# A change to a kernel

A Trainium2 kernel in raw Bass. Each change is traced through the code before it is run; then its result is given, and at the end why.

## The inputs

From the reference program:

~~~python
kernel_name = 'mk_gnn_resnorm_d1_gnn_r8_349c8b'
_drawn_inputs = setup_inputs
def setup_inputs(seed: int=0):
    np.random.seed(seed)
    _w = jnp.asarray
    def _rec_inputs():
        import jax
        import jax.numpy as jnp
        _gk = jax.random.key(seed)
        x = -0.0005121 + 1.001 * jax.random.normal(jax.random.fold_in(_gk, 1), (12500, 32), jnp.float32)
        src = jax.random.randint(jax.random.fold_in(_gk, 2), (200000,), 0, 12500, jnp.int32)
        dst = jax.random.randint(jax.random.fold_in(_gk, 3), (200000,), 0, 12500, jnp.int32)
        _o = jnp.argsort(dst, stable=True)
        src = src[_o]
        dst = dst[_o]
        edge_attr_4 = 0.000398945 + 1.00003 * jax.random.normal(jax.random.fold_in(_gk, 11), (200000, 4), jnp.float32)
        return (x, src, dst, edge_attr_4)
    x, src, dst, edge_attr_4 = _rec_inputs()
    def _L0_gnn_setup():
        import jax, jax.numpy as jnp
        import numpy as np
        N_NODES = 12500
        N_EDGES = 200000
        IN_DIM = 32
        HID = 64
        OUT_DIM = 32
        EDGE_DIM = 4
        key = jax.random.key(seed)
        ks = jax.random.split(key, 12)
        x = jax.random.normal(ks[0], (N_NODES, IN_DIM), dtype=jnp.float32)
        edge_index = jax.random.randint(ks[1], (2, N_EDGES), 0, N_NODES, dtype=jnp.int32)
        edge_attr = jax.random.normal(ks[2], (N_EDGES, EDGE_DIM), dtype=jnp.float32)
        def lin(k, fan_in, fan_out):
            kw, kb = jax.random.split(k)
            bound = 1.0 / np.sqrt(fan_in)
            W = jax.random.uniform(kw, (fan_in, fan_out), minval=-bound, maxval=bound, dtype=jnp.float32)
            b = jax.random.uniform(kb, (fan_out,), minval=-bound, maxval=bound, dtype=jnp.float32)
            return (W, b)
        W1, b1 = lin(ks[3], 2 * IN_DIM, HID)
        W2, b2 = lin(ks[4], HID, 2 * HID)
        W3, b3 = lin(ks[5], 2 * HID, HID)
        W4, b4 = lin(ks[6], HID, OUT_DIM)
        return {'x': x, 'edge_index': edge_index, 'edge_attr': edge_attr, 'W1': W1, 'b1': b1, 'W2': W2, 'b2': b2, 'W3': W3, 'b3': b3, 'W4': W4, 'b4': b4}
    _L0_gnn_all = _L0_gnn_setup()
    _L0_gnn_in = {k: v for k, v in _L0_gnn_all.items() if k in ('W1', 'b1', 'W2', 'b2', 'W3', 'b3', 'W4', 'b4')}
    del _L0_gnn_all
    return {'x': x, 'src': src, 'dst': dst, 'edge_attr_4': edge_attr_4, 'L0_gnn_W1': _L0_gnn_in['W1'], 'L0_gnn_b1': _L0_gnn_in['b1'], 'L0_gnn_W2': _L0_gnn_in['W2'], 'L0_gnn_b2': _L0_gnn_in['b2'], 'L0_gnn_W3': _L0_gnn_in['W3'], 'L0_gnn_b3': _L0_gnn_in['b3'], 'L0_gnn_W4': _L0_gnn_in['W4'], 'L0_gnn_b4': _L0_gnn_in['b4']}
def setup_inputs(seed=0):
    import zlib
    import numpy as np
    out = dict(_drawn_inputs(seed))
    spreads = {}
    factors = {'L0_gnn_W1': 2.815, 'L0_gnn_b1': 8.0, 'L0_gnn_b2': 5.433, 'L0_gnn_b3': 2.688}
    for name, (base, spread) in spreads.items():
        noise = np.random.default_rng([zlib.crc32(name.encode()), seed]).standard_normal(out[name].shape)
        drawn = base * np.exp(spread * noise) if base else spread * noise
        out[name] = jnp.asarray(drawn.astype(out[name].dtype))
    for name, factor in factors.items():
        out[name] = (out[name] * factor).astype(out[name].dtype)
    return out
~~~

## The kernel

This version passes the check below. Parts that the changes do not touch are left out, as marked.

~~~python
import concourse.bass as bass
from concourse import mybir
from contextlib import ExitStack
F32 = mybir.dt.float32
BF16 = mybir.dt.bfloat16
I32 = mybir.dt.int32
ALU = mybir.AluOpType
ACT = mybir.ActivationFunctionType
AX = mybir.AxisListType
N, E = 12500, 200000
D, H1, H2, H3 = 32, 64, 128, 64
O = 32
P = 128
EPS = 1e-5
T = P
J = 4
GE = J * T
G = -(-E // GE)
TILES = G * J
FULL = E // T
HALF = E - FULL * T
BLK = TILES // P
REST = TILES - BLK * P
# ... lines 24 to 36 stand in the diff
    with ctx:
        def sb(name, shape, dt):
# ... lines 39 to 79 stand in the diff
        x_nat = sb("x_nat", [NP, NC * D], F32)
# ... lines 81 to 91 stand in the diff
        h1 = sb("h1", [P, 2, GE], F32)
        h2 = sb("h2", [H2, 2, GE], F32)
        h3 = sb("h3", [P, 2, J, H3 + 1], F32)
        def last(v):
# ... lines 96 to 110 stand in the diff
        p_xc = ps[0:2 * D, 1, :]
        p_h1 = ps[:, 2, :]
        p_h2 = ps[:, 3, :]
# ... lines 114 to 144 stand in the diff
        def rows_of(v):
            return (v[0:BLK * P * T].rearrange("(b p e) -> p b e", p=P, e=T),
                    v[BLK * P * T:FULL * T].rearrange("(p e) -> p e", e=T))
        def end_of_pass(eng, off):
            eng.sem_inc(s_arrive, 1)
            eng.wait_ge(s_open, off + WIN)
        def normalise(pool, n):
# ... lines 152 to 159 stand in the diff
            act.wait_ge(s_var, n + 1)
            nc.scalar.activation(std[:, c0:c0 + w], var[:, c0:c0 + w], ACT.Sqrt, bias=eps[:, 0:1],
                                 scale=1.0 / O).then_inc(s_std, 1)
        def variance(dve, n):
            c0, w = CHUNKS[n]
            dve.wait_ge(s_sq, n + 1)
            nc.vector.tensor_reduce(var[:, c0:c0 + w], zq[:, c0:c0 + w, :], AX.X, ALU.add).then_inc(s_var, 1)
        def inverse(dve, n):
            c0, w = CHUNKS[n]
            dve.wait_ge(s_std, n + 1)
# ... lines 170 to 185 stand in the diff
            sp.dma_start(w1sub[D:2 * D, :], W1[D:2 * D, :]).then_inc(s_w, 16)
            sp.dma_start(w2s[0:H1, :], W2).then_inc(s_w, 16)
# ... lines 188 to 214 stand in the diff
                if not (isinstance(g, int) and g < R):
                    sp.wait_ge(s_px, g - R + 1)
                col = g if isinstance(g, int) else bass.ds(g, 1)
                col = base_i[0:1, g:g + 1] if isinstance(g, int) else base_i[0:1, col]
# ... lines 219 to 225 stand in the diff
                with sp.Fori(1, LOOPS) as i:
                    for u in range(R):
                        load(i * R + u, u)
                for g in range(LOOPS * R, G):
                    load(g, g % R)
                sp.wait_ge(s_acc, G)
                sp.wait_ge(s_arrive, 4)
                for s in per_pass:
                    sp.sem_clear(s)
# ... lines 235 to 307 stand in the diff
                return isinstance(g, int) and g < n
            def relu1(g, v):
                act.wait_ge(s_l1, g + 1)
                if not static_below(g, 2):
                    act.wait_ge(s_l2, g - 1)
                nc.scalar.activation(h1[0:H1, v, :], p_h1[0:H1, :], ACT.Relu, bias=b1s[:, 0:1]).then_inc(s_r1, 1)
            def relu2(g, v):
                act.wait_ge(s_l2, g + 1)
                if not static_below(g, 2):
                    act.wait_ge(s_l3, g - 1)
                nc.scalar.activation(h2[:, v, :], p_h2, ACT.Relu, bias=b2s[:, 0:1]).then_inc(s_r2, 1)
            def relu3(g, v):
                act.wait_ge(s_l3, g + 1)
# ... lines 321 to 324 left out
            def step(s, u, last=False):
                first = isinstance(s, int) and s == 0
                if not first:
                    relu2(s - 1, (u - 1) % 2)
                if not last:
                    relu1(s, u % 2)
                if not first:
                    relu3(s - 1, (u - 1) % 2)
            with act.Fori(0, end, WIN) as off:
# ... lines 334 to 337 left out
                        step(i * R + u, u)
                for s in range(LOOPS * R, G + 1):
                    step(s, s % R, last=s == G)
# ... lines 341 to 347 stand in the diff
            root(act, len(CHUNKS) - 1)
# ... lines 349 to 385 stand in the diff
                for j in range(J):
                    nc.tensor.transpose(p_xc[0:D, j * T:(j + 1) * T], xj[:, u, j, :], ident)
                nc.tensor.matmul(p_xc[D:2 * D, :], xwin[:, u, :], pick[:, v, :], start=True, stop=True).then_inc(s_px, 1)
            def layer1(g, v):
                pe.wait_ge(s_xc, g + 1)
                if not static_below(g, 1):
                    pe.wait_ge(s_r1, g)
                nc.tensor.matmul(p_h1, w1cat[:, :], xcat[:, v, :], start=True, stop=True).then_inc(s_l1, 1)
# ... lines 394 to 398 left out
            def layer3(g, v):
# ... lines 400 to 402 left out
                for j in range(J):
                    part = p_h3[:, j * H3:(j + 1) * H3]
                    nc.tensor.matmul(part, ones3[:, :], b3m[:, :], start=True, stop=False)
                    last = nc.tensor.matmul(part, h2[:, v, j * T:(j + 1) * T], w3s[:, :], start=False, stop=True)
                last.then_inc(s_l3, 1)
            def sum_window(g, v):
                pe.wait_ge(s_r3, g + 1)
                pe.wait_ge(s_oh, g + 1)
                if not static_below(g, 1):
                    pe.wait_ge(s_acc, g)
# ... lines 413 to 422 stand in the diff
                    layer2(s - 1, (u - 1) % 2)
# ... lines 424 to 441 stand in the diff
                    last = nc.tensor.matmul(ps[0:NP, n, c * (O + 1):(c + 1) * (O + 1)],
                                            sums[:, c0 + c:N:NC], w4s[:, :], start=True, stop=True)
                last.then_inc(s_fin, 1)
# ... lines 445 to 490 stand in the diff
            link(nc.vector.tensor_copy(b3p[:, 1, :], b3r[:, 0, :]))
            link(nc.vector.tensor_tensor(b3p[:, 2, :], b3r[:, 0, :], b3p[:, 1, :], ALU.subtract))
            link(nc.vector.tensor_scalar(b3r[:, 0, :], b3p[:, 0, :], cst[0:3, C_MASK:C_MASK + 1], None, ALU.mult))
            link(nc.vector.scalar_tensor_tensor(b3r[:, 1, :], b3p[:, 1, :], cst[0:3, C_MASK + 1:C_MASK + 2], b3r[:, 0, :],
# ... lines 495 to 527 stand in the diff
            def build_pick(g, v):
                dve.wait_ge(s_pd, g + 1)
                if not static_below(g, 2):
                    dve.wait_ge(s_px, g - 1)
                nc.vector.tensor_scalar(pick[:, v, :], p_dst, neg_base[0:K3, at(g)], node_off[0:K3, 0:1], ALU.add,
                                        ALU.is_equal).then_inc(s_pick, 1)
            def copy_x(g, v):
                dve.wait_ge(s_px, g + 1)
                if not static_below(g, 2):
                    dve.wait_ge(s_l1, g - 1)
                nc.vector.tensor_copy(xcat[0:2 * D, v, :], p_xc).then_inc(s_xc, 1)
            def add_sums(g):
                dve.wait_ge(s_agg, g + 1)
# ... lines 541 to 547 stand in the diff
                    dve.wait_ge(s_agg, g - 1)
                nc.vector.tensor_tensor(onehot[:, v, :, :], p_iota.rearrange("p (j w) -> p j w", j=J),
                                        dst_rel[:, at(g), :].rearrange("p a j -> p (a j)").unsqueeze(2)
                                        .to_broadcast([P, J, WIN]), ALU.is_equal).then_inc(s_oh, 1)
            def step(s, u):
# ... lines 553 to 560 stand in the diff
                    build_onehot(s, u % 2)
                if not static or s + 1 < G:
                    build_pick(s + 1, (u + 1) % 2)
            with dve.Fori(0, end, WIN) as off:
# ... lines 565 to 572 left out
                dve.wait_ge(s_acc, G)
                nc.vector.tensor_scalar(base_f[:, :], base_f[:, :], float(WIN), float(N), ALU.add, ALU.min).then_inc(s_acc, 1)
                dve.wait_ge(s_acc, G + 1)
                nc.vector.tensor_copy(base_i[:, :], base_f[:, :]).then_inc(s_acc, 1)
                nc.vector.tensor_scalar(node_off[:, :], node_off[:, :], float(WIN), None, ALU.add).then_inc(s_acc, 1)
# ... lines 578 to 603 stand in the diff
def kernel(**inputs):
    import numpy as _np
# ... lines 606 to 614 left out
    c = _np.zeros((P, C_END), _np.float32)
    c[:, C_ID:C_ID + P] = _np.eye(P)
# ... lines 617 to 624 stand in the diff
    build(nc, *args)
    r = _run(nc, [arrays], core_ids=[0])
    return r.results[0]["out_0"]
~~~

## The check

Each version is built for the chip and then run in the instruction-level simulator with its race detector on. The run must end, and the outputs must be finite and agree with the reference within bounds. A version can fail by a data race, a semaphore race, a deadlock, NaN or inf, wrong values, a read of memory that it has not written, or a refusal by the build. The simulator fills memory that was never written with NaN and refuses most reads of bytes that still belong to an earlier tile. The race detector takes semaphore waits and drains, with what follows from them, as order. Queue order serves between TensorE's matmuls and transposes, except in the row-tile case below; on another engine it does not order a compute instruction's write after an earlier compute instruction's read, whatever the distance. It also counts as data races, when nothing orders them, two engines on one PSUM bank and 32-partition quadrant, reads included; two matmuls from different row tiles of one tiling mode into one bank and quadrant; and two Pool instructions in which different Q7 cores both read or both write the same 16 partitions, the cores being counted from each operand's start partition. A wait on an engine's compute instruction covers its earlier compute instructions. Most reads of SBUF or PSUM bytes last written under another tensor's name are refused, padding included.

## Change 1, to the kernel above

~~~diff
--- before.py
+++ after.py
@@ -24,13 +24,14 @@
 WIN = P // 3
 K3 = 3 * WIN
 NPAD = N + WIN
-R = 4
+R = 6
 LOOPS = (G - R) // R
 NP = 125
 NC = N // NP
 CH = 15
 CHUNKS = [(c, min(CH, NC - c)) for c in range(0, NC, CH)]
-C_ID, C_IOTA, C_PMOD, C_MASK, C_DIG, C_END = 0, P, P + J * WIN, P + J * WIN + 1, P + J * WIN + 4, P + J * WIN + 4 + K3
+XH = 2
+C_ID, C_IOTA, C_PMOD, C_MASK, C_END = 0, P, P + J * WIN, P + J * WIN + 1, P + J * WIN + 4
 def build(nc, x, src, dst, W1, b1, W2, b2, W3, b3, W4, b4, consts, out):
     assert HALF * 2 == T and FULL == TILES - 2 and NP * NC == N
     ctx = ExitStack()
@@ -39,41 +40,40 @@
             return ctx.enter_context(nc.sbuf_tensor(name, shape, dt))
         def sem(name):
             return ctx.enter_context(nc.semaphore(name))
+        assert N < 2 ** 16
         x_parts = nc.dram_tensor("x_parts", (3, NPAD, D), BF16, kind="Internal").ap()
-        dst_digits = nc.dram_tensor("dst_digits", (2, TILES * T), BF16, kind="Internal").ap()
+        dst_parts = nc.dram_tensor("dst_parts", (2, TILES * T), BF16, kind="Internal").ap()
         cst = sb("cst", [P, C_END], F32)
         ident = cst[:, C_ID:C_ID + P]
-        digit_w = sb("digit_w", [2, K3], BF16)
+        ones2 = sb("ones2", [2, K3], BF16)
+        zero = sb("zero", [P, 1], F32)
         ones3 = sb("ones3", [3, P], BF16)
         node_off = sb("node_off", [P, 1], F32)
         w1cat = sb("w1cat", [P, P], F32)
         w1sub = sb("w1sub", [2 * D, H1], F32)
         w2s = sb("w2s", [P, H2], F32)
         w3s = sb("w3s", [H2, H3], F32)
-        w4s = sb("w4s", [H3 + 1, O + 1], F32)
+        w4s = sb("w4s", [P, O + 1], F32)
+        w4mean = sb("w4mean", [H3 + 1, 1], F32)
         b1s = sb("b1s", [H1, 1], F32)
         b2s = sb("b2s", [H2, 1], F32)
         b3s = sb("b3s", [3, H3], F32)
         b3r = sb("b3r", [3, 2, H3], F32)
         b3p = sb("b3p", [3, 3, H3], BF16)
         b3m = sb("b3m", [3, H3], BF16)
-        src_i = sb("src_i", [P, BLK + 1, T], I32)
-        dst_i = sb("dst_i", [P, BLK + 1, T], I32)
+        edge_i = sb("edge_i", [P, 2, BLK + 1, T], I32)
+        src_i, dst_i = edge_i[:, 0, :, :], edge_i[:, 1, :, :]
         edge_f = sb("edge_f", [P, 2, BLK + 1, T], F32)
         src_f, dst_f = edge_f[:, 0, :, :], edge_f[:, 1, :, :]
-        dig_i = sb("dig_i", [P, 2, BLK + 1, T], I32)
-        dig_b = sb("dig_b", [P, 2, BLK + 1, T], BF16)
+        dst_b = sb("dst_b", [P, 2, BLK + 1, T], BF16)
         tile_min = sb("tile_min", [P, BLK + 1], F32)
-        tile_max = sb("tile_max", [P, BLK + 1], F32)
-        diag = sb("diag", [P, 2, BLK + 1, T], F32)
-        diag_min, diag_max = diag[:, 0, :, :], diag[:, 1, :, :]
+        diag = sb("diag", [P, BLK + 1, T], F32)
         ones = sb("ones", [P, P], F32)
         src_t = sb("src_t", [P, TILES], I32)
-        dst_t = sb("dst_t", [P, TILES], F32)
-        dst_rel = dst_t[:, :].rearrange("p (g j) -> p g j", j=J)
+        dst_rel = sb("dst_rel", [P, G, J], F32)
         neg_base = sb("neg_base", [P, G], F32)
-        span = sb("span", [P, G], F32)
-        widest = sb("widest", [P, 1], F32)
+        farthest = sb("farthest", [P, 1], F32)
+        widest = sb("widest", [1, 1], F32)
         passes_end = sb("passes_end", [1, 1], I32)
         base_f = sb("base_f", [1, G], F32)
         base_i = sb("base_i", [1, G], I32)
@@ -81,11 +81,11 @@
         x_res = sb("x_res", [NP, NC * D], F32)
         x_p = sb("x_p", [NP, 3, NC * D], BF16)
         zpad = sb("zpad", [WIN, 3, D], BF16)
-        sums = sb("sums", [H3 + 1, NPAD], F32)
+        sums = sb("sums", [P, NPAD], F32)
         idx = sb("idx", [P, R, J], I32)
         xj = sb("xj", [P, R, J, D], F32)
         xwin = sb("xwin", [K3, R, D], BF16)
-        dig = sb("dig", [2, R, GE], BF16)
+        dstw = sb("dstw", [2, R, GE], BF16)
         pick = sb("pick", [K3, 2, GE], BF16)
         onehot = sb("onehot", [P, 2, J, WIN], F32)
         xcat = sb("xcat", [P, 2, GE], F32)
@@ -96,15 +96,14 @@
             return v[:, 0:NC * O].rearrange("p (c f) -> p c f", f=O)
         cnt = sb("cnt", [NP, NC], F32)
         rcnt = sb("rcnt", [NP, NC], F32)
-        z = last(x_res[:, :])
+        xc = last(x_res[:, :])
         zc = last(edge_f[0:NP, :, :, :].rearrange("p a b e -> p (a b e)"))
-        zq = last(dig_i[0:NP, :, :, :].rearrange("p a b e -> p (a b e)").bitcast(F32))
-        mean = sb("mean", [NP, NC], F32)
+        zq = last(edge_i[0:NP, :, :, :].rearrange("p a b e -> p (a b e)").bitcast(F32))
+        xmean = sb("xmean", [NP, NC], F32)
         var = sb("var", [NP, NC], F32)
         std = sb("std", [NP, NC], F32)
         rstd = sb("rstd", [NP, NC], F32)
         eps = sb("eps", [NP, 1], F32)
-        y = last(diag[0:NP, :, :, :].rearrange("p a b e -> p (a b e)"))
         ps = ctx.enter_context(nc.psum_tensor("ps", [P, 8, 512], F32))
         psf = ps[:, :, :].rearrange("p b n -> p (b n)")
         p_dst = ps[0:K3, 0, :]
@@ -114,31 +113,36 @@
         p_h3 = ps[:, 4, 0:J * H3]
         p_agg = ps[0:H3 + 1, 5, 0:WIN]
         p_iota = ps[:, 6, 0:J * WIN]
-        s_src, s_dst, s_cst = sem("src_in"), sem("dst_in"), sem("cst_in")
+        p_lo, p_hi = psf[:, 0:TILES], psf[:, 2048:2048 + TILES]
+        p_far = ps[0:1, 0, 0:P]
+        s_first, s_src, s_dst, s_cst = sem("first_indices_in"), sem("src_in"), sem("dst_in"), sem("cst_in")
         s_x, s_w = sem("x_in"), sem("weights_in")
         s_srcf, s_dstf = sem("src_as_float"), sem("dst_as_float")
-        s_srcT, s_dstT, s_dstTc, s_idx = sem("src_transposed"), sem("dst_transposed"), sem("dst_columns"), sem("indices")
-        s_diag, s_minb, s_maxb, s_base = sem("diagonals"), sem("tile_min_spread"), sem("tile_max_spread"), sem("bases")
-        s_digi, s_digb, s_digst = sem("digits_int"), sem("digits_bf16"), sem("digits_stored")
-        s_hi, s_mid, s_parts, s_xpst = sem("x_hi"), sem("x_mid"), sem("x_parts_ready"), sem("x_parts_stored")
-        s_res1, s_res2 = sem("x_minus_hi"), sem("x_minus_hi_mid")
-        s_wz = sem("zero_rows_set")
-        s_set, s_w4z = sem("constants_set"), sem("w4_zeroed")
+        s_srcT, s_dstT, s_idx = sem("src_transposed"), sem("dst_transposed"), sem("indices")
+        s_diag, s_minb, s_far, s_farT = sem("diagonals"), sem("minima_spread"), sem("farthest"), sem("farthest_as_row")
+        s_base = sem("bases")
+        s_dhi, s_dlo, s_dst_st = sem("dst_part0"), sem("dst_part1"), sem("dst_parts_stored")
+        s_hi, s_mid, s_lo, s_xst = sem("x_part0"), sem("x_part1"), sem("x_part2"), sem("x_parts_stored")
+        s_res = sem("x_minus_part0")
+        s_ones, s_zero, s_wz, s_set, s_w4z = (sem("ones_set"), sem("zero_set"), sem("zero_rows_set"), sem("pads_set"),
+                                              sem("w4_zeroed"))
+        s_sum0, s_ready = sem("sums_zeroed"), sem("weights_ready")
         s_vc = sem("vector_chain")
-        s_fin, s_rc, s_z, s_zc, s_sq, s_var, s_std, s_rstd, s_y, s_out = (
-            sem("final_product"), sem("z_free"), sem("z_ready"), sem("z_centred"), sem("z_squared"), sem("var_ready"),
-            sem("std_ready"), sem("rstd_ready"), sem("y_ready"), sem("out_stored"))
+        s_fin, s_z, s_sq, s_var, s_std, s_rstd, s_y, s_out = (
+            sem("final_product"), sem("z_ready"), sem("z_squared"), sem("var_ready"), sem("std_ready"),
+            sem("rstd_ready"), sem("y_ready"), sem("out_stored"))
         s_gath = [sem(f"gathered{u}") for u in range(R)]
         s_xwin = [sem(f"window_in{u}") for u in range(R)]
-        s_dig = [sem(f"digits_in{u}") for u in range(R)]
+        s_dwin = [sem(f"dst_row_in{u}") for u in range(R)]
         s_pd, s_px, s_l1, s_l2, s_l3, s_agg = (sem("dst_spread"), sem("x_in_psum"), sem("layer1"), sem("layer2"),
                                                sem("layer3"), sem("window_summed"))
         s_stage = sem("indices_staged")
+        s_stage0 = sem("first_pair_staged")
         s_begun = sem("gathers_begun")
         s_pick, s_oh, s_xc, s_acc = sem("pick_built"), sem("onehot_built"), sem("x_copied"), sem("sums_added")
         s_r1, s_r2, s_r3 = sem("relu1"), sem("relu2"), sem("relu3")
         s_arrive = sem("pass_arrived")
-        per_pass = [*s_gath, *s_xwin, *s_dig, s_pd, s_px, s_l1, s_l2, s_l3, s_agg, s_stage, s_begun, s_pick, s_oh, s_xc, s_acc,
+        per_pass = [*s_gath, *s_xwin, *s_dwin, s_pd, s_px, s_l1, s_l2, s_l3, s_agg, s_stage, s_stage0, s_begun, s_pick, s_oh, s_xc, s_acc,
                     s_r1, s_r2, s_r3, s_arrive]
         s_open = sem("pass_open")
         block = ctx.enter_context(nc.Block())
@@ -152,8 +156,7 @@
             c0, w = CHUNKS[n]
             at = slice(c0, c0 + w)
             pool.wait_ge(s_rstd, n + 1)
-            pool.wait_ge(s_zc, n + 1)
-            nc.gpsimd.tensor_tensor(y[:, at, :], zc[:, at, :], rstd[:, at].unsqueeze(2).to_broadcast([NP, w, O]),
+            nc.gpsimd.tensor_tensor(zc[:, at, :], zc[:, at, :], rstd[:, at].unsqueeze(2).to_broadcast([NP, w, O]),
                                     ALU.mult).then_inc(s_y, 1)
         def root(act, n):
             c0, w = CHUNKS[n]
@@ -170,16 +173,17 @@
             nc.vector.reciprocal(rstd[:, c0:c0 + w], std[:, c0:c0 + w]).then_inc(s_rstd, 1)
         @block.sync
         def _(sp):
-            for v, t, s in ((src, src_i, s_src), (dst, dst_i, s_dst)):
+            def load_edges(v, t, s):
                 full, rest = rows_of(v)
-                half = v[FULL * T:E].rearrange("(a e) -> a e", a=1)
                 sp.dma_start(t[:, 0:BLK, :], full).then_inc(s, 16)
                 sp.dma_start(t[0:REST - 2, BLK, :], rest).then_inc(s, 16)
-                for k in (REST - 2, REST - 1):
-                    for h in (0, HALF):
-                        sp.dma_start(t[k:k + 1, BLK, h:h + HALF], half).then_inc(s, 16)
-                if v is src:
-                    sp.dma_start(cst[:, :], consts).then_inc(s_cst, 16)
+                for h in (0, HALF):
+                    sp.dma_start(t[REST - 2:REST, BLK, h:h + HALF],
+                                 v[FULL * T:E].unsqueeze(0).to_broadcast([2, HALF])).then_inc(s, 16)
+            with nc.allow_non_contiguous_dma("four-byte runs, of two groups only"):
+                sp.dma_start(idx[:, 0:2, :], src[0:2 * GE].rearrange("(g j e) -> e g j", j=J, e=T)).then_inc(s_first, 16)
+            load_edges(dst, dst_i, s_dst)
+            load_edges(src, src_i, s_src)
             sp.wait_ge(s_wz, 1)
             sp.dma_start(w1cat[0:D, 0:H1], W1[D:2 * D, :]).then_inc(s_w, 16)
             sp.dma_start(w1cat[D:2 * D, 0:H1], W1[0:D, :]).then_inc(s_w, 16)
@@ -188,27 +192,25 @@
             sp.dma_start(w3s[:, :], W3).then_inc(s_w, 16)
             sp.dma_start(b1s[:, :], b1.rearrange("(n a) -> n a", a=1)).then_inc(s_w, 16)
             sp.dma_start(b2s[:, :], b2.rearrange("(n a) -> n a", a=1)).then_inc(s_w, 16)
-            for k in range(3):
-                sp.dma_start(b3s[k:k + 1, :], b3.rearrange("(a n) -> a n", a=1)).then_inc(s_w, 16)
+            sp.dma_start(b3s[:, :], b3.unsqueeze(0).to_broadcast([3, H3])).then_inc(s_w, 16)
             sp.wait_ge(s_w4z, 2)
             sp.dma_start(w4s[0:H3, 0:O], W4).then_inc(s_w, 16)
             sp.dma_start(w4s[H3:H3 + 1, 0:O], b4.rearrange("(a n) -> a n", a=1)).then_inc(s_w, 16)
-            sp.wait_ge(s_digb, 4)
-            for d in range(2):
-                row = dst_digits[d, :]
+            sp.wait_ge(s_dhi, 2)
+            sp.wait_ge(s_dlo, 2)
+            for k in range(2):
+                row = dst_parts[k, :]
                 sp.dma_start(row[0:BLK * P * T].rearrange("(b p e) -> p b e", p=P, e=T),
-                             dig_b[:, d, 0:BLK, :]).then_inc(s_digst, 16)
+                             dst_b[:, k, 0:BLK, :]).then_inc(s_dst_st, 16)
                 sp.dma_start(row[BLK * P * T:TILES * T].rearrange("(p e) -> p e", e=T),
-                             dig_b[0:REST, d, BLK, :]).then_inc(s_digst, 16)
-            sp.wait_ge(s_parts, 1)
-            sp.wait_ge(s_mid, 1)
-            sp.wait_ge(s_hi, 1)
+                             dst_b[0:REST, k, BLK, :]).then_inc(s_dst_st, 16)
             sp.wait_ge(s_set, 1)
-            for k in range(3):
-                sp.dma_start(x_parts[k, 0:N, :].rearrange("(p c) f -> p (c f)", p=NP), x_p[:, k, :]).then_inc(s_xpst, 16)
-                sp.dma_start(x_parts[k, N:NPAD, :], zpad[:, k, :]).then_inc(s_xpst, 16)
-            sp.wait_ge(s_digst, 4 * 16)
-            sp.wait_ge(s_xpst, 6 * 16)
+            sp.dma_start(x_parts[:, N:NPAD, :].rearrange("k n f -> n k f"), zpad[:, :, :]).then_inc(s_xst, 16)
+            for k, s in enumerate((s_hi, s_mid, s_lo)):
+                sp.wait_ge(s, XH)
+                sp.dma_start(x_parts[k, 0:N, :].rearrange("(p c) f -> p (c f)", p=NP), x_p[:, k, :]).then_inc(s_xst, 16)
+            sp.wait_ge(s_dst_st, 4 * 16)
+            sp.wait_ge(s_xst, 4 * 16)
             sp.wait_ge(s_base, 1)
             end = sp.value_load(passes_end[0:1, 0:1], min_val=1, max_val=N)
             def load(g, u):
@@ -219,7 +221,7 @@
                 first = sp.value_load(col, min_val=0, max_val=N)
                 sp.dma_start(xwin[:, u, :], x_parts[:, bass.ds(first, WIN), :]).then_inc(s_xwin[u], 16)
                 at = slice(g * GE, (g + 1) * GE) if isinstance(g, int) else bass.ds(g * GE, GE)
-                sp.dma_start(dig[:, u, :], dst_digits[:, at]).then_inc(s_dig[u], 16)
+                sp.dma_start(dstw[:, u, :], dst_parts[:, at]).then_inc(s_dwin[u], 16)
             with sp.Fori(0, end, WIN) as off:
                 for g in range(R):
                     load(g, g)
@@ -235,73 +237,73 @@
                 sp.sem_inc(s_open, WIN)
             for n, (c0, w) in enumerate(CHUNKS):
                 sp.wait_ge(s_y, n + 1)
-                sp.dma_start(out.rearrange("(p c) f -> p c f", p=NP)[:, c0:c0 + w, :], y[:, c0:c0 + w, :]).then_inc(s_out, 16)
+                sp.dma_start(out.rearrange("(p c) f -> p c f", p=NP)[:, c0:c0 + w, :], zc[:, c0:c0 + w, :]).then_inc(s_out, 16)
             sp.wait_ge(s_out, 16 * len(CHUNKS))
         @block.gpsimd
         def _(pool):
             nc.gpsimd.memset(zpad[:, :, :], 0.0).then_inc(s_set, 1)
-            nc.gpsimd.memset(sums[:, :], 0.0).then_inc(s_set, 1)
-            nc.gpsimd.memset(h3[:, :, :, :], 1.0).then_inc(s_set, 1)
             nc.gpsimd.memset(w4s[:, :], 0.0).then_inc(s_w4z, 1)
             pool.wait_ge(s_w4z, 1)
             nc.gpsimd.memset(w4s[H3:H3 + 1, O:O + 1], 1.0).then_inc(s_w4z, 1)
             def gather(g, u):
-                pool.wait_ge(s_stage, g + 1)
-                pool.sem_inc(s_begun, 1)
                 for j in range(J):
                     if isinstance(g, int) and g * J + j == TILES - 1:
                         break
                     pool.indirect_dma_start(out=xj[:, u, j, :], out_offset=None, in_=x,
                                             in_offset=bass.IndirectOffsetOnAxis(ap=idx[:, u, j:j + 1], axis=0))\
                         .then_inc(s_gath[u], 16)
-            for g in range(R):
-                gather(g, g)
+            def gather_turn(i, groups):
+                for u in range(groups):
+                    if u % 2 == 0:
+                        pool.wait_ge(s_stage, i * (R // 2) + u // 2)
+                        if not isinstance(i, int):
+                            pool.sem_inc(s_begun, 1)
+                    gather(i * R + u, u)
+            def gather_first():
+                for g in range(R):
+                    if g and g % 2 == 0:
+                        pool.wait_ge(s_stage, g // 2)
+                    gather(g, g)
+            pool.wait_ge(s_first, 16)
+            gather_first()
             pool.wait_ge(s_base, 1)
             end = pool.value_load(passes_end[0:1, 0:1], min_val=1, max_val=N)
             with pool.Fori(0, end, WIN) as off:
                 with pool.Fori(1, LOOPS) as i:
-                    for u in range(R):
-                        gather(i * R + u, u)
-                for g in range(LOOPS * R, G):
-                    gather(g, g % R)
+                    gather_turn(i, R)
+                for i in range(LOOPS, -(-G // R)):
+                    gather_turn(i, min(R, G - i * R))
                 for u in range(R):
                     pool.wait_ge(s_gath[u], 16 * sum(1 for t in range(TILES - 1) if t // J % R == u))
                 pool.dma_reset(range(s_gath[0].num, s_gath[-1].num + 1))
                 end_of_pass(pool, off)
                 pool.sem_inc(s_begun, 1)
                 with pool.If(off + WIN < end):
-                    for g in range(R):
-                        gather(g, g)
-            for n, (c0, w) in enumerate(CHUNKS):
-                at = slice(c0, c0 + w)
-                pool.wait_ge(s_z, n + 1)
-                nc.gpsimd.tensor_tensor(zc[:, at, :], z[:, at, :],
-                                        mean[:, at].unsqueeze(2).to_broadcast([NP, w, O]),
-                                        ALU.subtract).then_inc(s_zc, 1)
-                if n >= 1:
-                    normalise(pool, n - 1)
-            normalise(pool, len(CHUNKS) - 1)
+                    pool.wait_ge(s_stage0, 1)
+                    gather_first()
+            for n in range(len(CHUNKS)):
+                normalise(pool, n)
         @block.scalar
         def _(act):
+            def piece(h):
+                return slice(h * NC * D // XH, (h + 1) * NC * D // XH)
             act.dma_start(x_nat[:, :], x.rearrange("(p c) f -> p (c f)", p=NP)).then_inc(s_x, 16)
+            act.dma_start(cst[:, :], consts).then_inc(s_cst, 16)
+            act.wait_ge(s_dst, 4 * 16)
+            nc.scalar.activation(dst_b[:, 0, 0:BLK, :], dst_i[:, 0:BLK, :], ACT.Copy).then_inc(s_dhi, 1)
+            nc.scalar.activation(dst_b[0:REST, 0, BLK, :], dst_i[0:REST, BLK, :], ACT.Copy).then_inc(s_dhi, 1)
             act.wait_ge(s_srcT, BLK + 1)
-            for b in range(4):
-                n = min(512, TILES - 512 * b)
-                nc.scalar.activation(src_t[:, 512 * b:512 * b + n], ps[:, b, 0:n], ACT.Copy).then_inc(s_idx, 1)
-            act.wait_ge(s_dstT, BLK + 1)
-            for b in range(4):
-                n = min(512, TILES - 512 * b)
-                nc.scalar.activation(dst_t[:, 512 * b:512 * b + n], ps[:, 4 + b, 0:n], ACT.Copy).then_inc(s_dstTc, 1)
-            act.wait_ge(s_digi, 4)
-            for d in range(2):
-                nc.scalar.activation(dig_b[:, d, 0:BLK, :], dig_i[:, d, 0:BLK, :], ACT.Copy).then_inc(s_digb, 1)
-                nc.scalar.activation(dig_b[0:REST, d, BLK, :], dig_i[0:REST, d, BLK, :], ACT.Copy).then_inc(s_digb, 1)
+            nc.scalar.activation(src_t[:, :], p_lo, ACT.Copy).then_inc(s_idx, 1)
             act.wait_ge(s_x, 16)
-            nc.scalar.activation(x_p[:, 0, :], x_nat[:, :], ACT.Copy).then_inc(s_hi, 1)
-            act.wait_ge(s_res1, 1)
-            nc.scalar.activation(x_p[:, 1, :], x_res[:, :], ACT.Copy).then_inc(s_mid, 1)
-            act.wait_ge(s_w, 12 * 16)
-            act.wait_ge(s_set, 3)
+            for h in range(XH):
+                nc.scalar.activation(x_p[:, 0, piece(h)], x_nat[:, piece(h)], ACT.Copy).then_inc(s_hi, 1)
+            for h in range(XH):
+                act.wait_ge(s_res, h + 1)
+                nc.scalar.activation(x_p[:, 1, piece(h)], x_res[:, piece(h)], ACT.Copy).then_inc(s_mid, 1)
+            act.wait_ge(s_zero, 1)
+            nc.scalar.activation(sums[:, :], zero[:, 0:1].to_broadcast([P, NPAD]), ACT.Copy).then_inc(s_sum0, 1)
+            act.wait_ge(s_w, 10 * 16)
+            act.wait_ge(s_set, 2)
             act.wait_ge(s_base, 1)
             end = act.value_load(passes_end[0:1, 0:1], min_val=1, max_val=N)
             def static_below(g, n):
@@ -341,7 +343,7 @@
                 end_of_pass(act, off)
             for n, (c0, w) in enumerate(CHUNKS):
                 at = slice(c0, c0 + w)
-                act.wait_ge(s_zc, n + 1)
+                act.wait_ge(s_z, n + 1)
                 nc.scalar.activation(zq[:, at, :], zc[:, at, :], ACT.Square).then_inc(s_sq, 1)
                 if n >= 1:
                     root(act, n - 1)
@@ -349,37 +351,34 @@
         @block.tensor
         def _(pe):
             pe.wait_ge(s_cst, 16)
-            pe.wait_ge(s_srcf, 2)
+            for v, bank, ready, done in ((dst_f, 4, s_dstf, s_dstT), (src_f, 0, s_srcf, s_srcT)):
+                pe.wait_ge(ready, 2)
+                for b in range(BLK + 1):
+                    k = P if b < BLK else REST
+                    nc.tensor.transpose(ps[:, bank + b // 4, b % 4 * P:b % 4 * P + k], v[0:k, b, :], ident[0:k, 0:k])\
+                        .then_inc(done, 1)
+            pe.wait_ge(s_ones, 1)
+            pe.wait_ge(s_diag, 2)
+            pe.wait_ge(s_idx, 1)
             for b in range(BLK + 1):
                 k = P if b < BLK else REST
-                nc.tensor.transpose(ps[:, b // 4, b % 4 * P:b % 4 * P + k], src_f[0:k, b, :], ident[0:k, 0:k]).then_inc(s_srcT, 1)
-            pe.wait_ge(s_dstf, 2)
-            for b in range(BLK + 1):
-                k = P if b < BLK else REST
-                nc.tensor.transpose(ps[:, 4 + b // 4, b % 4 * P:b % 4 * P + k], dst_f[0:k, b, :], ident[0:k, 0:k]).then_inc(s_dstT, 1)
-            for n, (diag, bank, free, s) in enumerate(((diag_min, 0, s_idx, s_minb), (diag_max, 4, s_dstTc, s_maxb))):
-                pe.wait_ge(s_diag, 5 if n == 0 else 6)
-                pe.wait_ge(free, 4)
-                for b in range(BLK + 1):
-                    k = P if b < BLK else REST
-                    nc.tensor.matmul(ps[:, bank + b // 4, b % 4 * P:b % 4 * P + k], ones[0:k, :], diag[0:k, b, 0:k],
-                                     start=True, stop=True).then_inc(s, 1)
+                nc.tensor.matmul(ps[:, b // 4, b % 4 * P:b % 4 * P + k], ones[0:k, :], diag[0:k, b, 0:k],
+                                 start=True, stop=True).then_inc(s_minb, 1)
+            pe.wait_ge(s_far, 1)
+            nc.tensor.transpose(p_far, farthest[:, :], ident).then_inc(s_farT, 1)
             pe.wait_ge(s_base, 1)
             end = pe.value_load(passes_end[0:1, 0:1], min_val=1, max_val=N)
-            pe.wait_ge(s_w, 12 * 16)
-            pe.wait_ge(s_wz, 4)
+            pe.wait_ge(s_ready, 1)
             def static_below(g, n):
                 return isinstance(g, int) and g < n
-            def spread_dst(g, u):
-                pe.wait_ge(s_dig[u], turn(g, u, 16))
+            def spread_dst(g, u, i):
+                pe.wait_ge(s_dwin[u], 16 * (i + 1))
                 if not static_below(g, 1):
                     pe.wait_ge(s_pick, g)
-                nc.tensor.matmul(p_dst, digit_w[:, :], dig[:, u, :], start=True, stop=True).then_inc(s_pd, 1)
-            def turn(g, u, n):
-                return (g // R + 1) * n if isinstance(g, int) else (g - u + R) * (n // R)
-            def collect_x(g, u, v):
-                pe.wait_ge(s_gath[u], turn(g, u, 16 * J) - (16 if isinstance(g, int) and g == G - 1 else 0))
-                pe.wait_ge(s_xwin[u], turn(g, u, 16))
+                nc.tensor.matmul(p_dst, ones2[:, :], dstw[:, u, :], start=True, stop=True).then_inc(s_pd, 1)
+            def collect_x(g, u, i, v):
+                pe.wait_ge(s_gath[u], 16 * J * (i + 1) - (16 if isinstance(g, int) and g == G - 1 else 0))
+                pe.wait_ge(s_xwin[u], 16 * (i + 1))
                 pe.wait_ge(s_pick, g + 1)
                 if not static_below(g, 1):
                     pe.wait_ge(s_xc, g)
@@ -413,10 +412,10 @@
                 for j in range(J):
                     last = nc.tensor.matmul(p_agg, h3[:, v, j, :], onehot[:, v, j, :], start=j == 0, stop=j == J - 1)
                 last.then_inc(s_agg, 1)
-            def step(s, u):
+            def step(s, i, u):
                 static = isinstance(s, int)
                 if not static or s < G:
-                    collect_x(s, u, u % 2)
+                    collect_x(s, u, i, u % 2)
                 if not static or s >= 2:
                     sum_window(s - 2, u % 2)
                 if not static or 1 <= s <= G:
@@ -424,18 +423,18 @@
                 if not static or s < G:
                     layer1(s, u % 2)
                 if not static or s + 1 < G:
-                    spread_dst(s + 1, (u + 1) % R)
+                    spread_dst(s + 1, (u + 1) % R, i + (u + 1) // R)
                 if not static or 1 <= s <= G:
                     layer3(s - 1, (u - 1) % 2)
             with pe.Fori(0, end, WIN) as off:
-                spread_dst(0, 0)
+                spread_dst(0, 0, 0)
                 for s in range(R):
-                    step(s, s)
+                    step(s, 0, s)
                 with pe.Fori(1, LOOPS) as i:
                     for u in range(R):
-                        step(i * R + u, u)
+                        step(i * R + u, i, u)
                 for s in range(LOOPS * R, G + 2):
-                    step(s, s % R)
+                    step(s, s // R, s % R)
                 end_of_pass(pe, off)
             for n, (c0, w) in enumerate(CHUNKS):
                 for c in range(w):
@@ -445,46 +444,76 @@
         @block.vector
         def _(dve):
             chain = [0]
+            def piece(h):
+                return slice(h * NC * D // XH, (h + 1) * NC * D // XH)
             def at(g):
                 return slice(g, g + 1) if isinstance(g, int) else bass.ds(g, 1)
-            def stage_indices(g, u):
-                nc.vector.tensor_copy(idx[:, u, :], src_t[:, :].rearrange("p (g j) -> p g j", j=J)[:, at(g), :]
-                                      .rearrange("p a j -> p (a j)")).then_inc(s_stage, 1)
+            def stage_pair(g, u, s):
+                w = min(2 * J, TILES - g * J) if isinstance(g, int) else 2 * J
+                nc.vector.tensor_copy(idx[:, :, :].rearrange("p a j -> p (a j)")[:, u * J:u * J + w],
+                                      src_t[:, bass.ds(g * J, w)]).then_inc(s, 1)
             def link(ins):
                 chain[0] += 1
                 ins.then_inc(s_vc, 1)
                 dve.wait_ge(s_vc, chain[0])
             nc.vector.memset(w1cat[:, :], 0.0).then_inc(s_wz, 1)
-            nc.vector.memset(w2s[H1:P, :], 0.0).then_inc(s_wz, 1)
-            nc.vector.memset(xcat[2 * D:P, :, :], 0.0).then_inc(s_wz, 1)
-            nc.vector.memset(h1[H1:P, :, :], 0.0).then_inc(s_wz, 1)
-            dve.wait_ge(s_src, 6 * 16)
+            nc.vector.memset(zero[:, :], 0.0).then_inc(s_zero, 1)
+            nc.vector.memset(ones[:, :], 1.0).then_inc(s_ones, 1)
+            nc.vector.memset(h3[:, :, :, :], 1.0).then_inc(s_set, 1)
+            nc.vector.memset(w2s[H1:P, :], 0.0)
+            nc.vector.memset(ones2[:, :], 1.0)
+            nc.vector.memset(ones3[:, :], 1.0)
+            nc.vector.memset(eps[:, :], EPS)
+            dve.wait_ge(s_dst, 4 * 16)
+            nc.vector.tensor_copy(dst_f[:, 0:BLK, :], dst_i[:, 0:BLK, :]).then_inc(s_dstf, 1)
+            nc.vector.tensor_copy(dst_f[0:REST, BLK, :], dst_i[0:REST, BLK, :]).then_inc(s_dstf, 1)
+            dve.wait_ge(s_dstf, 2)
+            nc.vector.tensor_reduce(tile_min[:, 0:BLK], dst_f[:, 0:BLK, :], AX.X, ALU.min)
+            link(nc.vector.tensor_reduce(tile_min[0:REST, BLK:BLK + 1], dst_f[0:REST, BLK, :], AX.X, ALU.min))
+            dve.wait_ge(s_cst, 16)
+            nc.vector.tensor_tensor(diag[:, 0:BLK, :], ident.unsqueeze(1).to_broadcast([P, BLK, P]),
+                                    tile_min[:, 0:BLK].unsqueeze(2).to_broadcast([P, BLK, P]), ALU.mult).then_inc(s_diag, 1)
+            nc.vector.tensor_scalar(diag[0:REST, BLK, :], ident[0:REST, :], tile_min[0:REST, BLK:BLK + 1], None,
+                                    ALU.mult).then_inc(s_diag, 1)
+            dve.wait_ge(s_src, 4 * 16)
             nc.vector.tensor_copy(src_f[:, 0:BLK, :], src_i[:, 0:BLK, :]).then_inc(s_srcf, 1)
             nc.vector.tensor_copy(src_f[0:REST, BLK, :], src_i[0:REST, BLK, :]).then_inc(s_srcf, 1)
-            dve.wait_ge(s_dst, 6 * 16)
-            nc.vector.tensor_copy(dst_f[:, 0:BLK, :], dst_i[:, 0:BLK, :]).then_inc(s_dstf, 1)
-            nc.vector.tensor_copy(dst_f[0:REST, BLK, :], dst_i[0:REST, BLK, :]).then_inc(s_dstf, 1)
-            for d, (op, k) in enumerate(((ALU.arith_shift_right, 7), (ALU.bitwise_and, P - 1))):
-                nc.vector.tensor_scalar(dig_i[:, d, 0:BLK, :], dst_i[:, 0:BLK, :], k, None, op).then_inc(s_digi, 1)
-                nc.vector.tensor_scalar(dig_i[0:REST, d, BLK, :], dst_i[0:REST, BLK, :], k, None, op).then_inc(s_digi, 1)
-            dve.wait_ge(s_dstf, 2)
-            for t, op in ((tile_min, ALU.min), (tile_max, ALU.max)):
-                nc.vector.tensor_reduce(t[:, 0:BLK], dst_f[:, 0:BLK, :], AX.X, op)
-                link(nc.vector.tensor_reduce(t[0:REST, BLK:BLK + 1], dst_f[0:REST, BLK, :], AX.X, op))
-            nc.vector.memset(ones[:, :], 1.0).then_inc(s_diag, 1)
-            dve.wait_ge(s_cst, 16)
-            for diag, t in ((diag_min, tile_min), (diag_max, tile_max)):
-                nc.vector.tensor_tensor(diag[:, 0:BLK, :], ident.unsqueeze(1).to_broadcast([P, BLK, P]),
-                                        t[:, 0:BLK].unsqueeze(2).to_broadcast([P, BLK, P]), ALU.mult).then_inc(s_diag, 1)
-                nc.vector.tensor_scalar(diag[0:REST, BLK, :], ident[0:REST, :], t[0:REST, BLK:BLK + 1], None,
-                                        ALU.mult).then_inc(s_diag, 1)
-            nc.vector.memset(ones3[:, :], 1.0).then_inc(s_diag, 1)
-            dve.wait_ge(s_hi, 1)
-            nc.vector.tensor_tensor(x_res[:, :], x_nat[:, :], x_p[:, 0, :], ALU.subtract).then_inc(s_res1, 1)
-            nc.vector.tensor_copy(digit_w[:, :], cst[0:2, C_DIG:C_DIG + K3])
+            dve.wait_ge(s_dhi, 2)
+            nc.vector.tensor_tensor(dst_b[:, 1, 0:BLK, :], dst_f[:, 0:BLK, :], dst_b[:, 0, 0:BLK, :],
+                                    ALU.subtract).then_inc(s_dlo, 1)
+            nc.vector.tensor_tensor(dst_b[0:REST, 1, BLK, :], dst_f[0:REST, BLK, :], dst_b[0:REST, 0, BLK, :],
+                                    ALU.subtract).then_inc(s_dlo, 1)
+            dve.wait_ge(s_idx, 1)
+            for g in range(2, R, 2):
+                stage_pair(g, g, s_stage)
+            for h in range(XH):
+                dve.wait_ge(s_hi, h + 1)
+                nc.vector.tensor_tensor(x_res[:, piece(h)], x_nat[:, piece(h)], x_p[:, 0, piece(h)],
+                                        ALU.subtract).then_inc(s_res, 1)
+            dve.wait_ge(s_minb, BLK + 1)
+            link(nc.vector.tensor_reduce(neg_base[:, :], p_lo.rearrange("p (g j) -> p g j", j=J), AX.X,
+                                         ALU.min, negate=True))
+            link(nc.vector.tensor_scalar(base_f[:, :], neg_base[0:1, :], -1.0, None, ALU.mult))
+            nc.vector.tensor_copy(base_i[:, :], base_f[:, :])
+            dve.wait_ge(s_dstT, BLK + 1)
+            link(nc.vector.tensor_tensor(dst_rel[:, :, :], p_hi.rearrange("p (g j) -> p g j", j=J),
+                                         neg_base[:, :].unsqueeze(2).to_broadcast([P, G, J]), ALU.add))
+            nc.vector.tensor_reduce(farthest[:, :], dst_rel[:, :, :].rearrange("p g j -> p (g j)"), AX.X,
+                                    ALU.max).then_inc(s_far, 1)
+            for h in range(XH):
+                dve.wait_ge(s_mid, h + 1)
+                nc.vector.tensor_tensor(x_p[:, 2, piece(h)], x_res[:, piece(h)], x_p[:, 1, piece(h)],
+                                        ALU.subtract).then_inc(s_lo, 1)
+            dve.wait_ge(s_farT, 1)
+            link(nc.vector.tensor_reduce(widest[:, :], p_far, AX.X, ALU.max))
+            link(nc.vector.tensor_scalar(passes_end[:, :], widest[:, :], 1.0, None, ALU.add))
+            nc.vector.memset(dst_rel[HALF:P, G - 1, J - 2:J - 1], -1.0)
+            nc.vector.memset(dst_rel[:, G - 1, J - 1:J], -1.0)
             nc.vector.tensor_copy(node_off[:, :], cst[:, C_PMOD:C_PMOD + 1])
-            nc.vector.memset(eps[:, :], EPS)
-            dve.wait_ge(s_w, 12 * 16)
+            nc.vector.tensor_copy(p_iota, cst[:, C_IOTA:C_IOTA + J * WIN]).then_inc(s_base, 1)
+            nc.vector.memset(xcat[2 * D:P, :, :], 0.0)
+            nc.vector.memset(h1[H1:P, :, :], 0.0)
+            dve.wait_ge(s_w, 10 * 16)
             nc.vector.tensor_tensor(w1cat[D:2 * D, 0:H1], w1cat[D:2 * D, 0:H1], w1sub[D:2 * D, :], ALU.subtract)
             link(nc.vector.tensor_copy(b3p[:, 0, :], b3s[:, :]))
             link(nc.vector.tensor_tensor(b3r[:, 0, :], b3s[:, :], b3p[:, 0, :], ALU.subtract))
@@ -495,33 +524,16 @@
                                                 ALU.mult, ALU.add))
             link(nc.vector.scalar_tensor_tensor(b3r[:, 0, :], b3p[:, 2, :], cst[0:3, C_MASK + 2:C_MASK + 3], b3r[:, 1, :],
                                                 ALU.mult, ALU.add))
-            link(nc.vector.tensor_copy(b3m[:, :], b3r[:, 0, :]))
-            dve.wait_ge(s_idx, 4)
-            for g in range(R):
-                stage_indices(g, g)
-            dve.wait_ge(s_minb, BLK + 1)
-            link(nc.vector.tensor_reduce(neg_base[:, :], psf[:, 0:TILES].rearrange("p (g j) -> p g j", j=J), AX.X,
-                                         ALU.min, negate=True))
-            link(nc.vector.tensor_scalar(base_f[:, :], neg_base[0:1, :], -1.0, None, ALU.mult))
-            nc.vector.tensor_copy(base_i[:, :], base_f[:, :])
-            dve.wait_ge(s_dstTc, 4)
-            link(nc.vector.tensor_tensor(dst_rel[:, :, :], dst_t[:, :].rearrange("p (g j) -> p g j", j=J),
-                                         neg_base[:, :].unsqueeze(2).to_broadcast([P, G, J]), ALU.add))
-            nc.vector.memset(dst_rel[HALF:P, G - 1, J - 2:J - 1], -1.0)
-            nc.vector.memset(dst_rel[:, G - 1, J - 1:J], -1.0)
-            dve.wait_ge(s_maxb, BLK + 1)
-            link(nc.vector.tensor_reduce(span[:, :], psf[:, 2048:2048 + TILES].rearrange("p (g j) -> p g j", j=J), AX.X,
-                                         ALU.max))
-            link(nc.vector.tensor_tensor(span[:, :], span[:, :], neg_base[:, :], ALU.add))
-            link(nc.vector.tensor_reduce(widest[:, :], span[:, :], AX.X, ALU.max))
-            link(nc.vector.tensor_scalar(passes_end[:, :], widest[0:1, :], 1.0, None, ALU.add))
-            link(nc.vector.tensor_copy(p_iota, cst[:, C_IOTA:C_IOTA + J * WIN]))
-            dve.wait_ge(s_mid, 1)
-            dve.wait_ge(s_res1, 1)
-            nc.vector.tensor_tensor(x_p[:, 2, :], x_res[:, :], x_p[:, 1, :], ALU.subtract).then_inc(s_parts, 1)
-            dve.wait_ge(s_parts, 1)
-            dve.wait_ge(s_set, 3)
-            nc.vector.memset(widest[:, :], 0.0).then_inc(s_base, 1)
+            link(nc.vector.tensor_reduce(w4mean[:, :], w4s[0:H3 + 1, 0:O], AX.X, ALU.add))
+            link(nc.vector.tensor_scalar(w4mean[:, :], w4mean[:, :], -1.0 / O, None, ALU.mult))
+            nc.vector.tensor_scalar(w4s[0:H3 + 1, 0:O], w4s[0:H3 + 1, 0:O], w4mean[:, 0:1], None, ALU.add)
+            nc.vector.tensor_copy(b3m[:, :], b3r[:, 0, :]).then_inc(s_ready, 1)
+            xv = x_nat[:, :].rearrange("p (c f) -> p c f", f=D)
+            link(nc.vector.tensor_reduce(xmean[:, :], xv, AX.X, ALU.add))
+            link(nc.vector.tensor_scalar(xmean[:, :], xmean[:, :], 1.0 / D, None, ALU.mult))
+            dve.wait_ge(s_lo, XH)
+            nc.vector.tensor_tensor(xc, xv, xmean[:, :].unsqueeze(2).to_broadcast([NP, NC, D]), ALU.subtract)
+            dve.wait_ge(s_sum0, 1)
             end = dve.value_load(passes_end[0:1, 0:1], min_val=1, max_val=N)
             def static_below(g, n):
                 return isinstance(g, int) and g < n
@@ -541,7 +553,7 @@
                 if not static_below(g, 1):
                     dve.wait_ge(s_acc, g)
                 first = dve.value_load(base_i[0:1, at(g)], min_val=0, max_val=N)
-                win = sums[:, bass.ds(first, WIN)]
+                win = sums[0:H3 + 1, bass.ds(first, WIN)]
                 nc.vector.tensor_tensor(win, win, p_agg, ALU.add).then_inc(s_acc, 1)
             def build_onehot(g, v):
                 if not static_below(g, 2):
@@ -553,8 +565,8 @@
                 static = isinstance(s, int)
                 if not static or s < G:
                     copy_x(s, u % 2)
-                if not static or s + R < G:
-                    stage_indices(s + R, u)
+                if u % 2 and (not static or s + R - 1 < G):
+                    stage_pair(s + R - 1, u - 1, s_stage)
                 if not static or s >= 2:
                     add_sums(s - 2)
                 if not static or s < G:
@@ -578,26 +590,23 @@
                 nc.vector.tensor_scalar(p_iota, p_iota, float(WIN), None, ALU.add).then_inc(s_acc, 1)
                 dve.wait_ge(s_acc, G + 4)
                 end_of_pass(dve, off)
-                for g in range(R):
-                    stage_indices(g, g)
-            xv = x_nat[:, :].rearrange("p (c f) -> p c f", f=D)
+                stage_pair(0, 0, s_stage0)
+                for g in range(2, R, 2):
+                    stage_pair(g, g, s_stage)
             for n, (c0, w) in enumerate(CHUNKS):
                 cs = slice(c0, c0 + w)
                 prod = ps[0:NP, n, 0:w * (O + 1)].rearrange("p (c f) -> p c f", f=O + 1)
                 dve.wait_ge(s_fin, n + 1)
                 link(nc.vector.tensor_scalar(cnt[:, cs], prod[:, :, O], 1.0, None, ALU.max))
                 link(nc.vector.reciprocal(rcnt[:, cs], cnt[:, cs]))
-                link(nc.vector.tensor_tensor(z[:, cs, :], prod[:, :, 0:O], rcnt[:, cs].unsqueeze(2).to_broadcast([NP, w, O]),
-                                             ALU.mult))
-                link(nc.vector.tensor_tensor(z[:, cs, :], z[:, cs, :], xv[:, cs, :], ALU.add))
-                link(nc.vector.tensor_reduce(mean[:, cs], z[:, cs, :], AX.X, ALU.add))
-                nc.vector.tensor_scalar(mean[:, cs], mean[:, cs], 1.0 / O, None, ALU.mult).then_inc(s_z, 1)
                 if n >= 1:
                     variance(dve, n - 1)
-                if n >= 2:
-                    inverse(dve, n - 2)
+                link(nc.vector.tensor_tensor(zc[:, cs, :], prod[:, :, 0:O],
+                                             rcnt[:, cs].unsqueeze(2).to_broadcast([NP, w, O]), ALU.mult))
+                nc.vector.tensor_tensor(zc[:, cs, :], zc[:, cs, :], xc[:, cs, :], ALU.add).then_inc(s_z, 1)
+                if n >= 1:
+                    inverse(dve, n - 1)
             variance(dve, len(CHUNKS) - 1)
-            inverse(dve, len(CHUNKS) - 2)
             inverse(dve, len(CHUNKS) - 1)
 _INS = ['x', 'src', 'dst', 'L0_gnn_W1', 'L0_gnn_b1', 'L0_gnn_W2', 'L0_gnn_b2', 'L0_gnn_W3', 'L0_gnn_b3', 'L0_gnn_W4',
         'L0_gnn_b4']
@@ -617,8 +626,6 @@
     c[:, C_IOTA:C_IOTA + J * WIN] = _np.tile(_np.arange(WIN), J)
     c[:, C_PMOD] = _np.arange(P) % WIN
     c[0:3, C_MASK:C_MASK + 3] = _np.eye(3)
-    c[0, C_DIG:C_DIG + K3] = P
-    c[1, C_DIG:C_DIG + K3] = 1
     arrays["in_consts"] = c
     args.append(nc.dram_tensor("in_consts", c.shape, _mybir.dt.from_np(c.dtype), kind="ExternalInput").ap())
     args.append(nc.dram_tensor("out_0", (N, O), F32, kind="ExternalOutput").ap())
~~~

### Trace

1. The hunks in order.
   - `R` goes 4 to 6; `XH` is new; `C_DIG` goes.
   - `dig_i`, `dig_b`, `digit_w`, `tile_max`, `span`, `dst_t` and `y` go. `edge_i`, `dst_b`, `ones2`, `zero`, `w4mean`, `farthest` and `xmean` come. `sums` and `w4s` grow to 128 partitions, and `zc`, `zq`, `xc` alias `edge_f`, `edge_i`, `x_res`.
   - New semaphores: `s_first`, `s_far`, `s_farT`, `s_ready`, `s_sum0`, `s_stage0` and others.
   - SP: one broadcast DMA per tail half, `idx` slots 0 and 1 straight from `src`, new weight counts, `dst_parts` stores.
   - Pool: fewer memsets, gathers by pairs, in-place normalise.
   - ACT: `src_t` in one instruction, `sums` zeroed.
   - PE: new setup order, `p_far`, explicit turn index.
   - DVE: setup rewritten, `stage_pair`, shorter tail.

2. Constants: G = 391, TILES = 1564, BLK = 12, REST = 28, HALF = 64, WIN = 42, K3 = 126. With R = 6, LOOPS = 385 // 6 = 64, so dynamic groups are 6..383 and the static tail is 384..390. R is even, so `u % 2` still equals the parity of the group.

3. Does `s_stage` match the gathers? Pairs at g = 2 and 4 give values 1 and 2. `stage_pair(s + R - 1, u - 1, s_stage)` runs at odd s: s=1 stages g=6 (value 3), s=3 stages g=8 (4), s=385 stages g=390 (195, with `w` = 4). Pool waits `i * (R // 2) + u // 2`: g=6 needs 3, g=388 needs 194, g=390 needs 195. Values 1..195 all meet, so no hang.

4. Can staging overwrite indices still being read, or a gather overwrite `xj`? `copy_x(s)` comes first and waits `s_px >= s + 1`. At s=1 groups 0 and 1 have been gathered and transposed, which frees both `idx` slots and both `xj` slots of the pair. The initial `idx` DMA is covered by Pool's `wait_ge(s_first, 16)`, ahead of every gather.

5. PE turns: `spread_dst(s + 1, (u + 1) % R, i + (u + 1) // R)` at s=5 gives group 6, slot 0, wait 32. Tail group 390 has i = 65, and `16 * J * 66 - 16` = 4208. Slot 0 has 65 full groups and one with three gathers, 4160 + 48 = 4208. It is met exactly. Its missing `xj` tile holds old finite data, and `dst_rel[:, G - 1, J - 1:J]` is -1, so its onehot is zero.

6. DMA counts. `load_edges` issues 1 + 1 + 2 = 4, matching `4 * 16`. `s_w` has two `w1cat`, `w1sub`, `w2s`, `w3s`, `b1s`, `b2s`, `b3s`, two `w4s`: 10. `s_xst` has 4 and `s_dst_st` has 4. Rows 26 and 27 of the last block are filled in two halves of 64, so all 28 rows read later are written.

7. `s_set` is now incremented by Pool (`zpad`) and by DVE (`h3`), while SP has `sp.wait_ge(s_set, 1)` before reading `zpad`. Can the DVE increment release SP too soon? Earlier on SP stands `sp.wait_ge(s_w4z, 2)`, raised by Pool after the `zpad` memset, and `sp.wait_ge(s_dlo, 2)`, raised by DVE long after the `h3` memset. A wait on an engine's compute instruction covers its earlier compute instructions, so both increments precede this wait. ACT waits for 2. The suspicion closes.

8. PSUM setup. The dst transposes take banks 4–7 and src banks 0–3. ACT reads `p_lo` after `s_srcT` 13, and PE overwrites banks 0–3 only after `s_idx`. DVE reads `p_lo` after 13 `s_minb`, then `p_hi` after 13 `s_dstT`. `p_far` in bank 0 follows `s_far`, which comes after the linked `neg_base` reduction. The main loop enters bank 0 after `s_base`, past the linked read of `p_far`. `p_iota` overwrites bank 6 after the linked read of `p_hi`. Reads across several banks are allowed on trn2 by the Trainium skill's page on advanced details.

9. Is the `dst_rel` memset ordered after the `farthest` reduction that reads it? Queue order would not do on DVE. Between them stands `dve.wait_ge(s_farT, 1)`, which PE raises only after `s_far`. That round trip orders it. `base_i`, `node_off`, `p_iota` and the memsets lack links, but their DVE readers first wait on `s_pd`, `s_px` or `s_agg`, all from PE after `s_base`.

10. Values of the new split: `dst_b[:, 0]` is bf16 of at most 12499, where the spacing is 64. The remainder is an integer under 64, exact in bf16. `ones2` over two rows sums both in PSUM fp32, so `p_dst` is exact. `widest` is the largest `dst - base`, taken before the -1 fills, where tail copies are true edges. A group spans about 32 nodes, and `end` would open another pass if 42 did not suffice.

11. `w1cat`, `b3m`, `w4s`, `xcat` and `h1` pads, `ones2`, `ones3`: all precede the `s_ready` increment, and PE waits for it before the loop. The `w4mean` chain is linked. `sums` rows 65..127 are zeroed by ACT behind `s_zero`; DVE takes `s_sum0` before any `add_sums`; `w4s` rows there are zero from Pool. The K=128 final product therefore reads only finite written bytes.

12. Algebra: subtracting each row mean of `w4s` (bias row included, count column excluded) centres the aggregate, and `xc` centres x. Their sum is the centred z, also at count zero. `xc` overwrites `x_res` after `s_mid` and `s_lo`, so both readers are finished.

13. Tail. DVE chunk n does `variance(n - 1)`, writes `zc`, raises `s_z`, then `inverse(n - 1)`. ACT's `root(n - 1)` needs `s_z` n + 1, already raised by then, so no cycle. Pool's in-place `zc` write waits `s_rstd`, which follows `s_std`, `s_var` and the Square read. The aliases `edge_f` and `edge_i` keep their tensor names; 3200 floats fit in 3328, and earlier readers lie behind `s_fin` and `s_z`.

14. Pass end: `s_stage0` and `s_stage` rise after `s_open`, hence after the clears. No printed line waits on `s_begun`, and Pool raises it before arriving. SBUF shrinks on balance, as `dig_i`, half of `diag` and others went.

15. Weighing: no fault survived. The riskiest new access is SP's read of `zpad` behind a shared `s_set`, closed by `sp.wait_ge(s_w4z, 2)` and `sp.wait_ge(s_dlo, 2)`; next is the `dst_rel` memset, closed by `s_farT`. The forecast is a pass, with some doubt left for the builder's view of the new broadcast and strided DMA forms.

Verdict before the run: it passes the check (chance of passing: 86 in 100).

### Result

The version passed the check.

## Why change 1 passed

A near version failed with a data race:

~~~text
RaceCondition: Single-core race (core 0)
WRITE(zero) without proper synchronization with prior op READ(zero) which is Activation instruction #10, but this WRITE is only synchronized with Activation instructions through #9.
Prior Instruction I-930 : ACT Activation wait:S[zero_set]>=1 out=[dt.float32@sums_set:[[12542, 128], [1, 12542]]] in=[dt.float32@zero_set:[[1, 128], [0, 12542]], 0, 1, 0] func=ActivationFunctionType.Copy  update:S[sums_zeroed]++1
Current Instruction I-2094 : DVE Memset wait:S[vector_chain]>=7 out=[dt.float32@zero_set:[[1, 128], [1, 1]]] mode=Const constant=0  update:S[bases]++1
~~~

From that version to this one:

~~~diff
--- before.py
+++ after.py
@@ -511,6 +511,5 @@
             nc.vector.memset(dst_rel[:, G - 1, J - 1:J], -1.0)
             nc.vector.tensor_copy(node_off[:, :], cst[:, C_PMOD:C_PMOD + 1])
-            link(nc.vector.tensor_copy(p_iota, cst[:, C_IOTA:C_IOTA + J * WIN]))
-            nc.vector.memset(zero[:, :], 0.0).then_inc(s_base, 1)
+            nc.vector.tensor_copy(p_iota, cst[:, C_IOTA:C_IOTA + J * WIN]).then_inc(s_base, 1)
             nc.vector.memset(xcat[2 * D:P, :, :], 0.0)
             nc.vector.memset(h1[H1:P, :, :], 0.0)
~~~

The easiest place to break was the instruction that raises `s_base`. ACT fills `sums` from `zero[:, 0:1].to_broadcast([P, NPAD])`. DVE learns that this read is over only at `dve.wait_ge(s_sum0, 1)`, which stands after the setup.

The near version raised `s_base` on a second `nc.vector.memset(zero[:, :], 0.0)`, before that wait. Its message names the pair: Memset I-2094 writes `zero` while Activation I-930 (#10) may still read it, and DVE is synchronized with ACT only through #9. That fits `dve.wait_ge(s_mid, h + 1)`, whose last increment comes from the activation just before the fill.

In this version `.then_inc(s_base, 1)` sits on the `p_iota` copy. The only write of `zero` is the first memset, ahead of `s_zero`, for which ACT waits, so no write follows the read. The release is kept, because a wait on an engine's compute instruction covers its earlier compute ones, the `base_i` and `passes_end` writes included. The old kernel used `widest`, which only DVE touched, as the carrier.

The deciding rule, from the check's text and the message, is that a write after another engine's read needs a wait that covers the read. Both memsets store 0.0, so the near version's values on a chip would probably be unchanged (not run).

The trace in hindsight. Step 11 came nearest: it ordered the `sums` fill "behind `s_zero`" and took `s_sum0` before `add_sums`. It never asked whether anything rewrites `zero` after ACT starts reading, which is what the near version got wrong. Step 15 instead ranked the `zpad` read as riskiest.

One false step: 14, "Pool raises it before arriving". A `pool.sem_inc(s_begun, 1)` also stands after `end_of_pass(pool, off)`; that wait for `s_open` puts it after SP's clears. The counts 195, 4208 and 10 recount correctly.

The pass settles, for the build and the simulator, step 15's doubt about the broadcast and strided DMA forms.

To carry over. When a semaphore release moves between setup instructions, check that its carrier writes no buffer that another engine may still be reading, and that the wait covering that read precedes the write.
